# Decay-matrix construction moved to a log-domain mask and a per-chunk Exp with log-beta folded into the bias

A Trainium2 kernel in Tile, reviewed for correctness before it was run.

## The reference

~~~python
import numpy as np
import jax
import jax.numpy as jnp
def _softmax(x, axis=-1):
    return jax.nn.softmax(x, axis=axis)
def _gelu(x):
    return jax.nn.gelu(x, approximate=True)
def _silu(x):
    return jax.nn.silu(x)
def _sigmoid(x):
    return jax.nn.sigmoid(x)
def _layernorm(x, axis=-1, eps=1e-05):
    m = jnp.mean(x, axis=axis, keepdims=True)
    v = jnp.var(x, axis=axis, keepdims=True)
    return (x - m) / jnp.sqrt(v + eps)
def _scatter_add(tgt, idx, src, axis=0):
    return tgt.at[idx].add(src)
def _segment_sum(src, seg, n):
    return jax.ops.segment_sum(src, seg, n)
kernel_name = 'mk_prb_d1_jaxref_r4_efdf30'
def setup_inputs(seed: int=0):
    np.random.seed(seed)
    _w = jnp.asarray
    def _L0_attn_setup():
        import jax, jax.numpy as jnp
        import numpy as np
        H = 16
        DK = 128
        DV = 128
        HID = 512
        KS = 4
        def _causal_dwconv(x, w, b):
            xc = jnp.transpose(x, (0, 2, 1))
            out = jax.lax.conv_general_dilated(xc, w[:, None, :], window_strides=(1,), padding=[(KS - 1, 0)], feature_group_count=xc.shape[1], dimension_numbers=('NCH', 'OIH', 'NCH'))
            out = out + b[None, :, None]
            return jnp.transpose(out, (0, 2, 1))
        def _forward(x, Wq, Wk, Wv, Wa, ba, Wb, bb, Wg, Wo, qcw, qcb, kcw, kcb, vcw, vcb, ln_w, ln_b):
            B, T, _ = x.shape
            q = jax.nn.silu(_causal_dwconv(x @ Wq, qcw, qcb))
            k = jax.nn.silu(_causal_dwconv(x @ Wk, kcw, kcb))
            v = jax.nn.silu(_causal_dwconv(x @ Wv, vcw, vcb))
            q = q.reshape(B, T, H, DK)
            k = k.reshape(B, T, H, DK) * DK ** (-0.5)
            v = v.reshape(B, T, H, DV)
            alpha = jax.nn.sigmoid(x @ Wa + ba)
            beta = jax.nn.sigmoid(x @ Wb + bb)
            qT = jnp.transpose(q, (1, 0, 2, 3))
            kT = jnp.transpose(k, (1, 0, 2, 3))
            vT = jnp.transpose(v, (1, 0, 2, 3))
            aT = jnp.transpose(alpha, (1, 0, 2))
            bT = jnp.transpose(beta, (1, 0, 2))
            def step(S, inps):
                qt, kt, vt, at, bt = inps
                Sk = jnp.einsum('bhvk,bhk->bhv', S, kt)
                err = Sk - vt
                S = at[..., None, None] * S - bt[..., None, None] * (err[..., None] * kt[:, :, None, :])
                ot = jnp.einsum('bhvk,bhk->bhv', S, qt)
                return (S, ot)
            S0 = jnp.zeros((B, H, DV, DK), x.dtype)
            _, oT = jax.lax.scan(step, S0, (qT, kT, vT, aT, bT))
            o = jnp.transpose(oT, (1, 0, 2, 3))
            mu = jnp.mean(o, axis=-1, keepdims=True)
            var = jnp.mean(jnp.square(o - mu), axis=-1, keepdims=True)
            o = (o - mu) * jax.lax.rsqrt(var + 1e-05) * ln_w + ln_b
            g = jax.nn.sigmoid(x @ Wg).reshape(B, T, H, DV)
            o = (o * g).reshape(B, T, H * DV)
            return o @ Wo
        key = jax.random.key(seed)
        ks = jax.random.split(key, 16)
        s = 0.02
        inp = {'x': jax.random.normal(ks[0], (4, 512, HID), jnp.float32), 'Wq': jax.random.normal(ks[1], (HID, H * DK), jnp.float32) * s, 'Wk': jax.random.normal(ks[2], (HID, H * DK), jnp.float32) * s, 'Wv': jax.random.normal(ks[3], (HID, H * DV), jnp.float32) * s, 'Wa': jax.random.normal(ks[4], (HID, H), jnp.float32) * s, 'ba': jnp.zeros((H,), jnp.float32), 'Wb': jax.random.normal(ks[5], (HID, H), jnp.float32) * s, 'bb': jnp.zeros((H,), jnp.float32), 'Wg': jax.random.normal(ks[6], (HID, H * DV), jnp.float32) * s, 'Wo': jax.random.normal(ks[7], (H * DV, HID), jnp.float32) * s, 'qcw': jax.random.normal(ks[8], (H * DK, KS), jnp.float32) * 0.3, 'qcb': jnp.zeros((H * DK,), jnp.float32), 'kcw': jax.random.normal(ks[9], (H * DK, KS), jnp.float32) * 0.3, 'kcb': jnp.zeros((H * DK,), jnp.float32), 'vcw': jax.random.normal(ks[10], (H * DV, KS), jnp.float32) * 0.3, 'vcb': jnp.zeros((H * DV,), jnp.float32), 'ln_w': jnp.ones((DV,), jnp.float32), 'ln_b': jnp.zeros((DV,), jnp.float32)}
        return inp
    _L0_attn_in = _L0_attn_setup()
    def _L0_ffn_setup():
        import jax, jax.numpy as jnp
        import numpy as np
        E, H, I, TOPK = (16, 512, 352, 4)
        B, S = (2, 256)
        key = jax.random.key(seed)
        ks = jax.random.split(key, 6)
        hidden_states = jax.random.normal(ks[0], (B, S, H), dtype=jnp.float32)
        topk_idx = jax.random.randint(ks[1], (B, S, TOPK), 0, E)
        topk_weight = jax.random.uniform(ks[2], (B, S, TOPK), dtype=jnp.float32) / TOPK
        gate_weight = jax.random.normal(ks[3], (E, I, H), dtype=jnp.float32) * (1.0 / np.sqrt(H))
        up_weight = jax.random.normal(ks[4], (E, I, H), dtype=jnp.float32) * (1.0 / np.sqrt(H))
        down_weight = jax.random.normal(ks[5], (E, H, I), dtype=jnp.float32) * (1.0 / np.sqrt(I))
        return {'hidden_states': hidden_states, 'topk_idx': topk_idx, 'topk_weight': topk_weight, 'gate_weight': gate_weight, 'up_weight': up_weight, 'down_weight': down_weight}
    _L0_ffn_in = _L0_ffn_setup()
    _d = {'L0_attn_x': _L0_attn_in['x'], 'L0_attn_Wq': _L0_attn_in['Wq'], 'L0_attn_Wk': _L0_attn_in['Wk'], 'L0_attn_Wv': _L0_attn_in['Wv'], 'L0_attn_Wa': _L0_attn_in['Wa'], 'L0_attn_ba': _L0_attn_in['ba'], 'L0_attn_Wb': _L0_attn_in['Wb'], 'L0_attn_bb': _L0_attn_in['bb'], 'L0_attn_Wg': _L0_attn_in['Wg'], 'L0_attn_Wo': _L0_attn_in['Wo'], 'L0_attn_qcw': _L0_attn_in['qcw'], 'L0_attn_qcb': _L0_attn_in['qcb'], 'L0_attn_kcw': _L0_attn_in['kcw'], 'L0_attn_kcb': _L0_attn_in['kcb'], 'L0_attn_vcw': _L0_attn_in['vcw'], 'L0_attn_vcb': _L0_attn_in['vcb'], 'L0_attn_ln_w': _L0_attn_in['ln_w'], 'L0_attn_ln_b': _L0_attn_in['ln_b'], 'L0_ffn_topk_idx': _L0_ffn_in['topk_idx'], 'L0_ffn_topk_weight': _L0_ffn_in['topk_weight'], 'L0_ffn_gate_weight': _L0_ffn_in['gate_weight'], 'L0_ffn_up_weight': _L0_ffn_in['up_weight'], 'L0_ffn_down_weight': _L0_ffn_in['down_weight']}
    _x0 = _d['L0_attn_x']
    _d['L0_attn_x'] = jax.random.normal(jax.random.fold_in(jax.random.key(seed), 1), (2, 2048, 512), dtype=_x0.dtype)
    del _x0
    return _d
def reference(L0_attn_x, L0_attn_Wq, L0_attn_Wk, L0_attn_Wv, L0_attn_Wa, L0_attn_ba, L0_attn_Wb, L0_attn_bb, L0_attn_Wg, L0_attn_Wo, L0_attn_qcw, L0_attn_qcb, L0_attn_kcw, L0_attn_kcb, L0_attn_vcw, L0_attn_vcb, L0_attn_ln_w, L0_attn_ln_b, L0_ffn_topk_idx, L0_ffn_topk_weight, L0_ffn_gate_weight, L0_ffn_up_weight, L0_ffn_down_weight):
    def _L0_attn_ref(x, Wq, Wk, Wv, Wa, ba, Wb, bb, Wg, Wo, qcw, qcb, kcw, kcb, vcw, vcb, ln_w, ln_b):
        import jax, jax.numpy as jnp
        import numpy as np
        H = 16
        DK = 128
        DV = 128
        HID = 512
        KS = 4
        def _causal_dwconv(x, w, b):
            xc = jnp.transpose(x, (0, 2, 1))
            out = jax.lax.conv_general_dilated(xc, w[:, None, :], window_strides=(1,), padding=[(KS - 1, 0)], feature_group_count=xc.shape[1], dimension_numbers=('NCH', 'OIH', 'NCH'))
            out = out + b[None, :, None]
            return jnp.transpose(out, (0, 2, 1))
        def _forward(x, Wq, Wk, Wv, Wa, ba, Wb, bb, Wg, Wo, qcw, qcb, kcw, kcb, vcw, vcb, ln_w, ln_b):
            B, T, _ = x.shape
            q = jax.nn.silu(_causal_dwconv(x @ Wq, qcw, qcb))
            k = jax.nn.silu(_causal_dwconv(x @ Wk, kcw, kcb))
            v = jax.nn.silu(_causal_dwconv(x @ Wv, vcw, vcb))
            q = q.reshape(B, T, H, DK)
            k = k.reshape(B, T, H, DK) * DK ** (-0.5)
            v = v.reshape(B, T, H, DV)
            alpha = jax.nn.sigmoid(x @ Wa + ba)
            beta = jax.nn.sigmoid(x @ Wb + bb)
            qT = jnp.transpose(q, (1, 0, 2, 3))
            kT = jnp.transpose(k, (1, 0, 2, 3))
            vT = jnp.transpose(v, (1, 0, 2, 3))
            aT = jnp.transpose(alpha, (1, 0, 2))
            bT = jnp.transpose(beta, (1, 0, 2))
            def step(S, inps):
                qt, kt, vt, at, bt = inps
                Sk = jnp.einsum('bhvk,bhk->bhv', S, kt)
                err = Sk - vt
                S = at[..., None, None] * S - bt[..., None, None] * (err[..., None] * kt[:, :, None, :])
                ot = jnp.einsum('bhvk,bhk->bhv', S, qt)
                return (S, ot)
            S0 = jnp.zeros((B, H, DV, DK), x.dtype)
            _, oT = jax.lax.scan(step, S0, (qT, kT, vT, aT, bT))
            o = jnp.transpose(oT, (1, 0, 2, 3))
            mu = jnp.mean(o, axis=-1, keepdims=True)
            var = jnp.mean(jnp.square(o - mu), axis=-1, keepdims=True)
            o = (o - mu) * jax.lax.rsqrt(var + 1e-05) * ln_w + ln_b
            g = jax.nn.sigmoid(x @ Wg).reshape(B, T, H, DV)
            o = (o * g).reshape(B, T, H * DV)
            return o @ Wo
        return _forward(x, Wq, Wk, Wv, Wa, ba, Wb, bb, Wg, Wo, qcw, qcb, kcw, kcb, vcw, vcb, ln_w, ln_b)
    def _L0_ffn_ref(hidden_states, topk_idx, topk_weight, gate_weight, up_weight, down_weight):
        import jax, jax.numpy as jnp
        import numpy as np
        E, H, I, TOPK = (16, 512, 352, 4)
        B, S = (2, 256)
        b, s, h = hidden_states.shape
        n_tokens = b * s
        topk = topk_idx.shape[-1]
        x = hidden_states.reshape(n_tokens, h)
        flat_expert = topk_idx.reshape(-1)
        flat_weight = topk_weight.reshape(-1).astype(hidden_states.dtype)
        perm = jnp.argsort(flat_expert)
        tok = jnp.repeat(jnp.arange(n_tokens), topk)[perm]
        xs = x[tok]
        group_sizes = jnp.bincount(flat_expert, length=E).astype(jnp.int32)
        gate = jax.lax.ragged_dot(xs, jnp.swapaxes(gate_weight, 1, 2), group_sizes)
        up = jax.lax.ragged_dot(xs, jnp.swapaxes(up_weight, 1, 2), group_sizes)
        h_act = jax.nn.silu(gate) * up
        down = jax.lax.ragged_dot(h_act, jnp.swapaxes(down_weight, 1, 2), group_sizes)
        w_sorted = flat_weight[perm]
        out = jnp.zeros((n_tokens, h), hidden_states.dtype).at[tok].add(down * w_sorted[:, None])
        return out.reshape(b, s, h)
    x = L0_attn_x
    xn = _layernorm(x, axis=-1)
    x = x + _L0_attn_ref(xn, L0_attn_Wq, L0_attn_Wk, L0_attn_Wv, L0_attn_Wa, L0_attn_ba, L0_attn_Wb, L0_attn_bb, L0_attn_Wg, L0_attn_Wo, L0_attn_qcw, L0_attn_qcb, L0_attn_kcw, L0_attn_kcb, L0_attn_vcw, L0_attn_vcb, L0_attn_ln_w, L0_attn_ln_b) + _L0_ffn_ref(xn, L0_ffn_topk_idx, L0_ffn_topk_weight, L0_ffn_gate_weight, L0_ffn_up_weight, L0_ffn_down_weight)
    return x
_drawn_inputs = setup_inputs
def setup_inputs(seed=0):
    import zlib
    import numpy as np
    out = dict(_drawn_inputs(seed))
    spreads = {'L0_attn_ba': (0.0, 0.8),
     'L0_attn_bb': (0.0, 0.765),
     'L0_attn_qcb': (0.0, 0.1),
     'L0_attn_kcb': (0.0, 0.1),
     'L0_attn_vcb': (0.0, 0.1),
     'L0_attn_ln_w': (1.0, 0.2),
     'L0_attn_ln_b': (0.0, 0.1)}
    factors = {}
    for name, (base, spread) in spreads.items():
        noise = np.random.default_rng([zlib.crc32(name.encode()), seed]).standard_normal(out[name].shape)
        drawn = base * np.exp(spread * noise) if base else spread * noise
        out[name] = jnp.asarray(drawn.astype(out[name].dtype))
    for name, factor in factors.items():
        out[name] = (out[name] * factor).astype(out[name].dtype)
    return out
~~~

## The kernel before

This version passed the check below.

~~~python
from contextlib import ExitStack
import concourse.bass as bass
import concourse.tile as tile
from concourse import mybir
from concourse._compat import with_exitstack
F32 = mybir.dt.float32
I32 = mybir.dt.int32
AF = mybir.ActivationFunctionType
ALU = mybir.AluOpType
PSUM = bass.MemoryType.PSUM
DRAM = bass.MemoryType.DRAM
P = 128
NB, T, HID = 2, 2048, 512
H, D, KS = 16, 128, 4
C = 128
NC = T // C
BLK = 512
NBK = T // BLK
CB = BLK // C
NKT = HID // P
HG = 2
NP = H // HG
NHC = HG * NC
Q = 32
NQ = C // Q
NE, FI, TOPK, NFT = 16, 352, 4, 512
FT = [(0, 128), (128, 128), (256, 96)]
EPS = 1e-5
DW = C + 1
LEVELS = [32, 64]
K_ID, K_LE, K_LT, K_GT, K_ONE = range(5)
K_LVL = {n: 5 + i for i, n in enumerate(LEVELS)}
N_CONST = 5 + len(LEVELS)
@with_exitstack
def block_kernel(ctx, tc, x, wq, wk, wv, wg, wo, wa, wb, ba, bb, par, consts,
                 topk_idx, topk_w, gwT, uwT, dwT, out):
    nc = tc.nc
    cp = ctx.enter_context(tc.tile_pool(name="const", bufs=1))
    dp = ctx.enter_context(tc.tile_pool(name="spill", bufs=1, space=DRAM))
    ps_p = ctx.enter_context(tc.tile_pool(name="ps_p", bufs=2, space=PSUM))
    ps_l = ctx.enter_context(tc.tile_pool(name="ps_l", bufs=3, space=PSUM))
    ps_c = ctx.enter_context(tc.tile_pool(name="ps_c", bufs=3, space=PSUM))
    def bank(pool, tag):
        return pool.tile([P, 512], F32, tag=tag, name=tag)
    cst = cp.tile([P, N_CONST, P], F32)
    nc.sync.dma_start(out=cst, in_=consts.rearrange("p (n j) -> p n j", j=P))
    ident = cst[:, K_ID, :]
    def over(m, *dims):
        a = cst[:, m, :]
        return bass.AP(a.tensor, a.offset, [a.ap[0], *[(0, d) for d in dims], a.ap[1]])
    prm = cp.tile([P, 3 * H * (KS + 1) + 2], F32)
    nc.sync.dma_start(out=prm, in_=par)
    def tap(p, h, j):
        o = (p * H + h) * KS + j
        return prm[:, o:o + 1]
    def cbias(p, h):
        o = 3 * H * KS + p * H + h
        return prm[:, o:o + 1]
    lnh = cp.tile([P, 2], F32)
    nc.vector.tensor_scalar(lnh, prm[:, 3 * H * (KS + 1):], 0.5, None, ALU.mult)
    mhalf = cp.tile([P, 4], F32)
    nc.vector.memset(mhalf, -0.5)
    gtot = [cp.tile([P, NC, H], F32, tag=f"gtot{b}", name=f"gtot{b}") for b in range(NB)]
    gd0 = [cp.tile([P, NC, H], F32, tag=f"gd0{b}", name=f"gd0{b}") for b in range(NB)]
    gd1 = [cp.tile([P, NC, H], F32, tag=f"gd1{b}", name=f"gd1{b}") for b in range(NB)]
    halo = [[cp.tile([P, KS - 1], F32, tag=f"halo{p}{h}", name=f"halo{p}{h}") for h in range(HG)]
            for p in range(3)]
    xT_d = dp.tile([NBK, P, NKT * BLK], F32, name="xT_d")
    rows_d = [dp.tile([2, H, T], F32, name=f"rows_d{b}") for b in range(NB)]
    dec_d = [[[dp.tile([P, CB * HG * DW], F32, name=f"dec_d{b}_{p}_{k}") for k in range(NBK)]
              for p in range(NP)] for b in range(NB)]
    oT_d = [[dp.tile([P, H, C], F32, name=f"oT_d{b}_{c}") for c in range(NC)] for b in range(NB)]
    moe_d = [dp.tile([P, HID], F32, name=f"moe_d{c}") for c in range(NFT // P)]
    k_d = [[dp.tile([HG, P, BLK], F32, name=f"k_d{u}_{k}") for k in range(NBK)]
           for u in range(NB * NP)]
    aT_d = [dp.tile([P, NHC, C], F32, name=f"aT_d{u}") for u in range(NB * NP)]
    X_d = [dp.tile([2, HG, NQ, NC, Q * Q], F32, name=f"X_d{u}") for u in range(NB * NP)]
    xp = ctx.enter_context(tc.tile_pool(name="xT", bufs=5))
    ap = ctx.enter_context(tc.tile_pool(name="first", bufs=1))
    cvp = ctx.enter_context(tc.tile_pool(name="conv", bufs=3))
    xT = {}
    def conv_silu(ps, p, h0, h, blk, dst):
        raw = cvp.tile([P, KS - 1 + BLK], F32, tag="raw", name="raw")
        if blk == 0:
            nc.gpsimd.memset(raw[:, 0:KS - 1], 0.0)
        else:
            nc.gpsimd.tensor_copy(raw[:, 0:KS - 1], halo[p][h])
        nc.scalar.copy(raw[:, KS - 1:], ps)
        if blk < NBK - 1:
            nc.gpsimd.tensor_copy(halo[p][h], raw[:, BLK:])
        cv = cvp.tile([P, BLK], F32, tag="cv", name="cv")
        nc.scalar.activation(cv, ps, AF.Identity, bias=cbias(p, h0 + h), scale=tap(p, h0 + h, KS - 1))
        for j in range(KS - 2, -1, -1):
            nc.vector.scalar_tensor_tensor(
                cv, raw[:, j:j + BLK], tap(p, h0 + h, j), cv, ALU.mult, ALU.add)
        nc.scalar.activation(dst, cv, AF.Silu)
    def load_w(pool, tag, w, h0, name):
        t = pool.tile([P, NKT, HG * D], F32, tag=tag, name=name, bufs=1)
        nc.sync.dma_start(out=t, in_=w[:, h0 * D:(h0 + HG) * D].rearrange("(k p) f -> p k f", p=P))
        return t
    def proj(w, h, xt):
        ps = bank(ps_p, "p")
        for k in range(NKT):
            nc.tensor.matmul(ps, lhsT=w[:, k, h * D:(h + 1) * D], rhs=xt[:, k, :],
                             start=(k == 0), stop=(k == NKT - 1))
        return ps
    def first(u):
        b, hp = divmod(u, NP)
        h0 = hp * HG
        w = load_w(ap, "wk", wk, h0, f"wk{u}")
        for blk in range(NBK):
            xt = get_xT(b, blk)
            for h in range(HG):
                dec = ap.tile([P, CB, DW], F32, tag="decA", name="decA", bufs=2)
                nc.sync.dma_start(
                    out=dec, in_=dec_d[b][hp][blk][:, h * CB * DW:(h + 1) * CB * DW]
                    .rearrange("p (c j) -> p c j", c=CB))
                ps = proj(w, h, xt)
                kt = ap.tile([P, BLK], F32, tag="kf", name="kf", bufs=2)
                conv_silu(ps, 1, h0, h, blk, kt)
                nc.sync.dma_start(out=k_d[u][blk][h], in_=kt)
                yield
                pk = bank(ps_p, "p")
                for c in range(CB):
                    a = kt[:, c * C:(c + 1) * C]
                    nc.tensor.matmul(pk[:, c * C:(c + 1) * C], lhsT=a, rhs=a, start=True, stop=True)
                aT = ap.tile([P, CB, C], F32, tag="aTf", name="aTf", bufs=2)
                nc.vector.scalar_tensor_tensor(
                    aT, pk.rearrange("p (c j) -> p c j", c=CB), -1.0 / D, dec[:, :, 0:C],
                    ALU.mult, ALU.mult)
                o = h * NC + blk * CB
                nc.sync.dma_start(out=aT_d[u][:, o:o + CB, :], in_=aT)
                yield
        Y = ap.tile([P, Q, Q], F32, tag="Y", name="Y")
        for h in range(HG):
            for g in range(NQ):
                o = (h * NQ + g) * NC
                nc.sync.dma_start(
                    out=Y[o:o + NC], in_=aT_d[u][g * Q:(g + 1) * Q, h * NC:(h + 1) * NC,
                                                 g * Q:(g + 1) * Q].rearrange("j c i -> c j i"))
        yield
        for j in range(1, Q - 1):
            n = Q - 1 - j
            t = ap.tile([P, (Q // 2) * (Q // 2)], F32, tag="t", name="t")
            t = t[:, 0:n * j].rearrange("p (c i) -> p c i", i=n)
            col, row = Y[:, 0:j, j:j + 1], Y[:, j:j + 1, j + 1:]
            nc.gpsimd.tensor_tensor(
                t, bass.AP(col.tensor, col.offset, [col.ap[0], (Q, j), (0, n)]),
                bass.AP(row.tensor, row.offset, [row.ap[0], (0, j), (1, n)]), ALU.mult)
            nc.gpsimd.tensor_tensor(Y[:, 0:j, j + 1:], Y[:, 0:j, j + 1:], t, ALU.add)
            if j % 4 == 0:
                yield
        diag = Y[:, 0, 0:1]
        nc.gpsimd.memset(bass.AP(diag.tensor, diag.offset, [diag.ap[0], (Q + 1, Q)]), 1.0)
        X = ap.tile([P, Q, Q], F32, tag="X", name="X")
        nc.gpsimd.tensor_copy(X, Y.rearrange("p j i -> p i j"))
        for s, t in enumerate((X, Y)):
            nc.sync.dma_start(out=X_d[u][s].rearrange("h g c e -> (h g c) e"),
                              in_=t.rearrange("p i j -> p (i j)"))
        yield
    def get_xT(b, blk):
        if (b, blk) not in xT:
            t = xp.tile([P, NKT, BLK], F32, tag="xT", name=f"xT{b}_{blk}")
            nc.sync.dma_start(out=t, in_=xT_d[blk].rearrange("p (k t) -> p k t", k=NKT))
            xT[b, blk] = t
        return xT[b, blk]
    def dec_unit(pool, b, hp, blk, cin, beta):
        h0 = hp * HG
        row = pool.tile([P, HG, BLK], F32, tag="row", name="row")
        nc.sync.dma_start(
            out=row, in_=rows_d[b][0, h0:h0 + HG, blk * BLK:(blk + 1) * BLK].partition_broadcast(P))
        dec = pool.tile([P, HG * CB, DW], F32, tag="dec", name="dec")
        nc.gpsimd.memset(dec[:, :, 0:1], 0.0)
        for h in range(HG):
            for c in range(CB):
                ci = blk * CB + c
                nc.gpsimd.tensor_scalar(
                    row[:, h, c * C:(c + 1) * C], row[:, h, c * C:(c + 1) * C],
                    cin[:, ci, h0 + h:h0 + h + 1], 0.0, ALU.subtract, ALU.min)
        nc.scalar.activation(dec[:, :, 1:], row.rearrange("p h (c j) -> p (h c) j", c=CB), AF.Exp)
        for h in range(HG):
            for c in range(CB):
                ci, n = blk * CB + c, h * CB + c
                nc.vector.scalar_tensor_tensor(
                    dec[:, n, 1:], dec[:, n, 1:], beta[:, ci, h0 + h:h0 + h + 1], cst[:, K_LE, :],
                    ALU.mult, ALU.mult)
        nc.sync.dma_start(out=dec_d[b][hp][blk], in_=dec.rearrange("p c j -> p (c j)"))
    with ExitStack() as es:
        pre = es.enter_context(tc.tile_pool(name="pre", bufs=1))
        wab = pre.tile([P, NKT, 2 * H], F32, tag="wab", name="wab")
        nc.sync.dma_start(out=wab[:, :, 0:H], in_=wa.rearrange("(k p) h -> p k h", p=P))
        nc.sync.dma_start(out=wab[:, :, H:], in_=wb.rearrange("(k p) h -> p k h", p=P))
        bab = pre.tile([P, 2 * H], F32, tag="bab", name="bab")
        nc.sync.dma_start(out=bab[:, 0:H], in_=ba.partition_broadcast(P))
        nc.sync.dma_start(out=bab[:, H:], in_=bb.partition_broadcast(P))
        cin = [pre.tile([P, NC, H], F32, tag=f"cin{b}", name=f"cin{b}") for b in range(NB)]
        beta = [pre.tile([P, NC, H], F32, tag=f"beta{b}", name=f"beta{b}") for b in range(NB)]
        acc = pre.tile([P, NFT // P, HID], F32, tag="acc", name="acc")
        np_ = es.enter_context(tc.tile_pool(name="norm", bufs=2))
        def norm(b):
            psg = bank(ps_l, "l")
            for g in range(NBK):
                xin = [np_.tile([P, HID], F32, tag="xin", name="xin", bufs=5) for _ in range(CB)]
                for i in range(CB):
                    c = g * CB + i
                    nc.sync.dma_start(out=xin[i], in_=x[b, c * C:(c + 1) * C, :])
                mv = np_.tile([P, CB, 2], F32, tag="mv", name="mv")
                for i in range(CB):
                    st = np_.tile([P, 6], F32, tag="st", name="st")
                    nc.vector.bn_stats(st, xin[i])
                    nc.vector.bn_aggr(mv[:, i, :], st)
                ve = np_.tile([P, CB], F32, tag="ve", name="ve")
                nc.vector.tensor_scalar(ve, mv[:, :, 1], EPS, None, ALU.add)
                rs = np_.tile([P, CB], F32, tag="rs", name="rs")
                nc.gpsimd.tensor_tensor(rs, ve, mhalf[:, 0:CB], ALU.pow)
                if b == 0:
                    xt = xT[b, g] = xp.tile([P, NKT, BLK], F32, tag="xT", name=f"xT{b}_{g}")
                else:
                    xt = np_.tile([P, NKT, BLK], F32, tag="xt", name="xt", bufs=1)
                for i in range(CB):
                    c, ts = g * CB + i, slice(i * C, (i + 1) * C)
                    xn = np_.tile([P, HID], F32, tag="xn", name="xn")
                    nc.vector.tensor_scalar(
                        xn, xin[i], mv[:, i, 0:1], rs[:, i:i + 1], ALU.subtract, ALU.mult)
                    pt = bank(ps_c, "c")
                    for k in range(NKT):
                        nc.tensor.transpose(pt[:, k * P:(k + 1) * P], xn[:, k * P:(k + 1) * P], ident)
                    nc.scalar.copy(xt[:, :, ts], pt.rearrange("p (k t) -> p k t", k=NKT))
                    for k in range(NKT):
                        nc.tensor.matmul(
                            psg[:, c * 2 * H:(c + 1) * 2 * H], lhsT=xt[:, k, ts],
                            rhs=wab[:, k, :], start=(k == 0), stop=(k == NKT - 1))
                    yield
                if b > 0:
                    nc.sync.dma_start(out=xT_d[g].rearrange("p (k t) -> p k t", k=NKT), in_=xt)
            z = np_.tile([P, NC, 2 * H], F32, tag="z", name="z", bufs=1)
            nc.vector.tensor_tensor(
                z, psg.rearrange("p (c h) -> p c h", c=NC),
                bass.AP(bab.tensor, bab.offset, [bab.ap[0], (0, NC), bab.ap[1]]), ALU.add)
            az = np_.tile([P, NC, 2 * H], F32, tag="az", name="az", bufs=1)
            nc.vector.scalar_tensor_tensor(az, z, -1.0, z, ALU.mult, ALU.max)
            ez = np_.tile([P, NC, 2 * H], F32, tag="ez", name="ez", bufs=1)
            nc.scalar.activation(ez, az, AF.Exp, scale=-1.0)
            lg = np_.tile([P, NC, H], F32, tag="lg", name="lg", bufs=1)
            nc.scalar.activation(lg, ez[:, :, 0:H], AF.Ln, bias=1.0)
            la = np_.tile([P, NC, H], F32, tag="la", name="la")
            nc.vector.scalar_tensor_tensor(la, z[:, :, 0:H], 0.0, lg, ALU.min, ALU.subtract)
            den = np_.tile([P, NC, H], F32, tag="den", name="den")
            nc.vector.tensor_scalar(den, ez[:, :, H:], 1.0, None, ALU.add)
            nc.vector.reciprocal(den, den)
            nc.vector.scalar_tensor_tensor(beta[b], z[:, :, H:], 0.0, ez[:, :, H:], ALU.is_ge, ALU.max)
            nc.vector.tensor_tensor(beta[b], beta[b], den, ALU.mult)
            yield
            laf = la.rearrange("p c h -> p (c h)")
            two = np_.tile([P, 2, H, NC], F32, tag="two", name="two", bufs=1)
            for name, m in (("in", K_LE), ("ex", K_LT), ("sf", K_GT), ("to", K_ONE)):
                pc = bank(ps_c, "c")
                nc.tensor.matmul(pc[:, 0:NC * H], lhsT=cst[:, m, :], rhs=laf, start=True, stop=True)
                s = pc[:, 0:NC * H].rearrange("p (c h) -> p c h", c=NC)
                if name == "in":
                    nc.vector.tensor_copy(cin[b], s)
                    nc.vector.tensor_copy(two[:, 0].rearrange("p h c -> p c h"), s)
                    nc.scalar.activation(two[:, 1].rearrange("p h c -> p c h"), s, AF.Exp)
                elif name == "to":
                    nc.scalar.activation(gtot[b], s, AF.Exp)
                elif name == "ex":
                    nc.scalar.activation(gd0[b], s, AF.Exp)
                    nc.vector.tensor_scalar(gd0[b], gd0[b], -(D ** -0.5), None, ALU.mult)
                else:
                    sf = np_.tile([P, NC, H], F32, tag="sf", name="sf")
                    nc.scalar.activation(sf, s, AF.Exp)
                    nc.vector.scalar_tensor_tensor(
                        gd1[b], sf, D ** -0.5, beta[b], ALU.mult, ALU.mult)
            twof = two.rearrange("p s h c -> p (s h c)")
            for s in range(2):
                pt = bank(ps_c, "c")
                rt = np_.tile([P, 2, C], F32, tag="rt", name="rt")
                for i in range(2):
                    o = (2 * s + i) * P
                    nc.tensor.transpose(pt[:, i * C:(i + 1) * C], twof[:, o:o + P], ident)
                nc.scalar.copy(rt, pt[:, 0:2 * C].rearrange("p (i t) -> p i t", i=2))
                for i in range(2):
                    nc.sync.dma_start(
                        out=rows_d[b][s, 8 * i:8 * (i + 1), :].rearrange("h (c t) -> (h c) t", c=NC),
                        in_=rt[:, i, :])
            yield
        def drain(*gens):
            for g in gens:
                for _ in g:
                    pass
        drain(norm(0))
        ex = experts(tc, nc, bank, ps_p, ps_l, xT[0, 0], acc, moe_d, topk_idx, topk_w, gwT, uwT, dwT)
        def others():
            for blk in range(NBK):
                dec_unit(np_, 0, 0, blk, cin[0], beta[0])
                yield
            n1 = norm(1)
            for _ in n1:
                yield
            for b in range(NB):
                for hp in range(NP):
                    for blk in range(NBK):
                        if (b, hp) != (0, 0):
                            dec_unit(np_, b, hp, blk, cin[b], beta[b])
                            yield
        ot = others()
        f0 = first(0)
        for i, _ in enumerate(ex):
            for _ in range(2):
                next(ot, None)
            if i > 4:
                next(f0, None)
        drain(ot, f0)
    def bcast(a, n):
        return bass.AP(a.tensor, a.offset, [*a.ap, (0, n)])
    def v3(t):
        return t.rearrange("p (h j) -> p h j", h=HG)
    HW = HG * D
    def recurrence(b):
        with ExitStack() as es:
            bp = es.enter_context(tc.tile_pool(name=f"blk{b}", bufs=2, reuse_waits="tile"))
            k2 = es.enter_context(tc.tile_pool(name=f"chunk{b}", bufs=2, reuse_waits="tile"))
            iDs = [k2.tile([P, 2 * HG, C], F32, tag=f"iD{i}", name=f"iD{b}_{i}", bufs=1) for i in range(3)]
            for t in iDs:
                nc.gpsimd.memset(t, 0.0)
            blocks = [(b * NP + hp, blk) for hp in range(NP) for blk in range(NBK)]
            WS = (("wq", wq), ("wv", wv), ("wg", wg))
            ws, have, found, state = {}, {}, {}, {}
            def projection(n):
                u, blk = blocks[n]
                h0 = (u % NP) * HG
                if u not in ws:
                    ws[u] = [load_w(bp, tag, w, h0, f"{tag}{u}") for tag, w in WS]
                w = ws[u]
                decs, vs, gs = [], [], []
                for h in range(HG):
                    dec = bp.tile([P, CB, DW], F32, tag="decB", name="decB", bufs=4)
                    nc.sync.dma_start(
                        out=dec, in_=dec_d[b][u % NP][blk][:, h * CB * DW:(h + 1) * CB * DW]
                        .rearrange("p (c j) -> p c j", c=CB))
                    decs.append(dec)
                gin = bp.tile([P, HG, BLK], F32, tag="gin", name="gin", bufs=1)
                nc.sync.dma_start(
                    out=gin,
                    in_=rows_d[b][1, h0:h0 + HG, blk * BLK:(blk + 1) * BLK].partition_broadcast(P))
                kt = bp.tile([P, HG, BLK], F32, tag="k", name="k")
                nc.sync.dma_start(out=kt, in_=k_d[u][blk].rearrange("h p t -> p h t"))
                aT = bp.tile([P, HG, CB, C], F32, tag="aT", name="aT")
                nc.sync.dma_start(
                    out=aT, in_=aT_d[u].rearrange("p (h c) j -> p h c j", h=HG)
                    [:, :, blk * CB:(blk + 1) * CB, :])
                qt = bp.tile([P, HG, BLK], F32, tag="q", name="q")
                qg = bp.tile([P, HG, BLK], F32, tag="qg", name="qg")
                for h in range(HG):
                    ps = proj(w[0], h, xT[b, blk])
                    conv_silu(ps, 0, h0, h, blk, qt[:, h, :])
                    yield
                    ps = proj(w[1], h, xT[b, blk])
                    v = bp.tile([P, BLK], F32, tag="v", name="v", bufs=4)
                    conv_silu(ps, 2, h0, h, blk, v)
                    vs.append(v)
                    yield
                nc.gpsimd.tensor_tensor(qg, qt, gin, ALU.mult)
                for h in range(HG):
                    ps = proj(w[2], h, xT[b, blk])
                    g = bp.tile([P, BLK], F32, tag="g", name="g", bufs=4)
                    nc.scalar.activation(g, ps, AF.Tanh, scale=0.5)
                    gs.append(g)
                    yield
                if blk == NBK - 1 and n + 1 < len(blocks):
                    h2 = (u + 1) % NP * HG
                    ws[u + 1] = [load_w(bp, tag, w, h2, f"{tag}{u + 1}") for tag, w in WS]
                have[n] = (decs, kt, aT, qt, qg, vs, gs)
            def before(n, c):
                u, blk = blocks[n]
                hs = slice((u % NP) * HG, (u % NP) * HG + HG)
                decs, kt, aT, qt, _, vs, _ = have[n]
                ci, cs = blk * CB + c, slice(c * C, (c + 1) * C)
                iD = iDs[(n * CB + c) % len(iDs)]
                for g in range(NQ):
                    nc.sync.dma_start(
                        out=iD[g * Q:(g + 1) * Q, :, g * Q:(g + 1) * Q],
                        in_=X_d[u][:, :, g, ci, :].rearrange("s h (i j) -> i (s h) j", j=Q))
                iD = iD.rearrange("p (s h) j -> p s h j", s=2)
                pk = bank(ps_l, "l")
                for h in range(HG):
                    nc.tensor.matmul(pk[:, h * C:(h + 1) * C], lhsT=kt[:, h, cs], rhs=qt[:, h, cs],
                                     start=True, stop=True)
                pT = k2.tile([P, HG, C], F32, tag="pT", name="pT", bufs=3)
                for h in range(HG):
                    nc.vector.scalar_tensor_tensor(
                        pT[:, h, :], pk[:, h * C:(h + 1) * C], D ** -0.5, decs[h][:, c, 1:],
                        ALU.mult, ALU.mult)
                yield
                pkv = bank(ps_l, "l")
                for h in range(HG):
                    nc.tensor.transpose(pkv[:, h * D:(h + 1) * D], kt[:, h, cs], ident)
                    nc.tensor.transpose(pkv[:, HW + h * D:HW + (h + 1) * D], vs[h][:, cs], ident)
                kv = k2.tile([P, 2, HG, D], F32, tag="kv", name="kv")
                nc.scalar.copy(kv.rearrange("p s h j -> p (s h j)"), pkv)
                kg = k2.tile([P, HG, D], F32, tag="kg", name="kg", bufs=3)
                nc.gpsimd.tensor_tensor(kg, kv[:, 0], bcast(gd1[b][:, ci, hs], D), ALU.mult)
                yield
                for n_ in LEVELS:
                    last = n_ == LEVELS[-1]
                    px = bank(ps_l, "l")
                    for h in range(HG):
                        nc.tensor.matmul(px[:, h * C:(h + 1) * C], lhsT=aT[:, h, c, :],
                                         rhs=iD[:, 0, h, :], start=True, stop=True)
                    xs = k2.tile([P, HG, C], F32, tag="xs", name="xs")
                    nc.vector.tensor_tensor(xs, v3(px[:, 0:HW]), over(K_LVL[n_], HG), ALU.mult)
                    yield
                    pz = bank(ps_l, "l")
                    for h in range(HG):
                        if not last:
                            nc.tensor.matmul(pz[:, h * C:(h + 1) * C], lhsT=iD[:, 1, h, :],
                                             rhs=xs[:, h, :], start=True, stop=True)
                        nc.tensor.matmul(pz[:, HW + h * C:HW + (h + 1) * C], lhsT=xs[:, h, :],
                                         rhs=iD[:, 1, h, :], start=True, stop=True)
                    if last:
                        inv = k2.tile([P, HG, C], F32, tag="inv", name="inv", bufs=3)
                        nc.vector.tensor_tensor(inv, v3(pz[:, HW:]), iD[:, 1], ALU.add)
                    else:
                        i2 = k2.tile([P, 2, HG, C], F32, tag="i2", name="i2")
                        nc.vector.tensor_tensor(
                            i2.rearrange("p s h j -> p (s h) j"), pz.rearrange("p (s j) -> p s j", j=C),
                            iD.rearrange("p s h j -> p (s h) j"), ALU.add)
                        iD = i2
                    yield
                found[n, c] = (pT, kv, kg, inv)
            def after(n, c):
                u, blk = blocks[n]
                h0 = (u % NP) * HG
                _, kt, _, _, qg, _, gs = have[n]
                pT, kv, kg, inv = found.pop((n, c))
                ci, cs = blk * CB + c, slice(c * C, (c + 1) * C)
                S = state.get(u)
                if S is None:
                    r = kv[:, 1]
                else:
                    pq = bank(ps_c, "c")
                    for h in range(HG):
                        nc.tensor.matmul(pq[:, h * D:(h + 1) * D], lhsT=kt[:, h, cs], rhs=S[:, h, :],
                                         start=True, stop=True)
                    r = k2.tile([P, HG, D], F32, tag="r", name="r")
                    for h in range(HG):
                        nc.vector.scalar_tensor_tensor(
                            r[:, h, :], pq[:, h * D:(h + 1) * D], gd0[b][:, ci, h0 + h:h0 + h + 1],
                            kv[:, 1, h, :], ALU.mult, ALU.add)
                yield
                pw = bank(ps_c, "c")
                for h in range(HG):
                    nc.tensor.matmul(pw[:, h * D:(h + 1) * D], lhsT=inv[:, h, :], rhs=r[:, h, :],
                                     start=True, stop=True)
                w = k2.tile([P, HG, D], F32, tag="w", name="w")
                nc.scalar.copy(w, v3(pw[:, 0:HW]))
                yield
                pss = bank(ps_c, "c")
                for h in range(HG):
                    nc.tensor.matmul(pss[:, h * D:(h + 1) * D], lhsT=kg[:, h, :], rhs=w[:, h, :],
                                     start=True, stop=True)
                S2 = k2.tile([P, HG, D], F32, tag="S", name="S")
                if S is None:
                    nc.vector.tensor_copy(S2, v3(pss[:, 0:HW]))
                else:
                    for h in range(HG):
                        nc.vector.scalar_tensor_tensor(
                            S2[:, h, :], S[:, h, :], gtot[b][:, ci, h0 + h:h0 + h + 1],
                            pss[:, h * D:(h + 1) * D], ALU.mult, ALU.add)
                state[u] = S2
                po = bank(ps_c, "c")
                for h in range(HG):
                    nc.tensor.matmul(po[:, h * D:(h + 1) * D], lhsT=pT[:, h, :], rhs=w[:, h, :],
                                     start=True, stop=S is None)
                    if S is not None:
                        nc.tensor.matmul(po[:, h * D:(h + 1) * D], lhsT=qg[:, h, cs], rhs=S[:, h, :],
                                         start=False, stop=True)
                yield
                mv = k2.tile([P, HG, 2], F32, tag="mv", name="mv")
                for h in range(HG):
                    st = k2.tile([P, 6], F32, tag="st", name="st")
                    nc.vector.bn_stats(st, po[:, h * D:(h + 1) * D])
                    nc.vector.bn_aggr(mv[:, h, :], st)
                rs = k2.tile([P, HG], F32, tag="rs", name="rs")
                nc.gpsimd.tensor_scalar(rs, mv[:, :, 1], EPS, None, ALU.add)
                nc.gpsimd.tensor_tensor(rs, rs, mhalf[:, 0:HG], ALU.pow)
                o = k2.tile([P, HG, D], F32, tag="o", name="o")
                for h in range(HG):
                    nc.vector.tensor_scalar(o[:, h, :], po[:, h * D:(h + 1) * D], mv[:, h, 0:1],
                                            rs[:, h:h + 1], ALU.subtract, ALU.mult)
                yield
                pt = bank(ps_c, "c")
                for h in range(HG):
                    nc.tensor.transpose(pt[:, h * C:(h + 1) * C], o[:, h, :], ident)
                oT = k2.tile([P, HG, C], F32, tag="oT", name="oT")
                nc.scalar.activation(oT, v3(pt[:, 0:HW]), AF.Identity, bias=lnh[:, 1:2], scale=lnh[:, 0:1])
                for h in range(HG):
                    nc.vector.scalar_tensor_tensor(
                        oT[:, h, :], gs[h][:, cs], 1.0, oT[:, h, :], ALU.add, ALU.mult)
                nc.sync.dma_start(out=oT_d[b][ci][:, h0:h0 + HG, :], in_=oT)
                yield
            for _ in projection(0):
                pass
            steps = [(n, c) for n in range(len(blocks)) for c in range(CB)]
            nxt, fst = iter(()), iter(())
            for m, at in enumerate([*steps, None]):
                a = before(*at) if at else iter(())
                z = after(*steps[m - 1]) if m else iter(())
                if at:
                    n, c = at
                    u, blk = blocks[n]
                    if c == 0:
                        for _ in nxt:
                            pass
                        nxt = projection(n + 1) if n + 1 < len(blocks) else iter(())
                        if blk == 0:
                            for _ in fst:
                                pass
                            fst = first(u + 1) if u + 1 < NB * NP else iter(())
                for tick in range(6):
                    next(a, None)
                    next(z, None)
                    if tick in (1, 4):
                        next(nxt, None)
                    if tick in (0, 3) and at and (blk, c) != (0, 0):
                        next(fst, None)
                for g in (a, z):
                    for _ in g:
                        pass
            for _ in fst:
                pass
    def final(b):
        with tc.tile_pool(name=f"final{b}", bufs=2, reuse_waits="tile") as fp:
            wos = []
            for h in range(H):
                t = fp.tile([P, HID], F32, tag=f"wo{h}", name=f"wo{b}_{h}", bufs=1)
                nc.sync.dma_start(out=t, in_=wo[h * D:(h + 1) * D, :])
                wos.append(t)
            for c in range(NC):
                oT = fp.tile([P, H, C], F32, tag="oTf", name="oTf", bufs=3)
                nc.sync.dma_start(out=oT, in_=oT_d[b][c])
                xin = fp.tile([P, HID], F32, tag="xf", name="xf")
                nc.sync.dma_start(out=xin, in_=x[b, c * C:(c + 1) * C, :])
                if b == 0 and c < NFT // P:
                    me = fp.tile([P, HID], F32, tag="mf", name="mf")
                    nc.sync.dma_start(out=me, in_=moe_d[c])
                    nc.gpsimd.tensor_tensor(xin, xin, me, ALU.add)
                py = bank(ps_p, "p")
                for h in range(H):
                    nc.tensor.matmul(py, lhsT=oT[:, h, :], rhs=wos[h], start=(h == 0), stop=(h == H - 1))
                nc.vector.tensor_tensor(xin, py, xin, ALU.add)
                nc.sync.dma_start(out=out[b, c * C:(c + 1) * C, :], in_=xin)
    for b in range(NB):
        recurrence(b)
        final(b)
def experts(tc, nc, bank, ps_p, ps_m, xt, acc, moe_d, topk_idx, topk_w, gwT, uwT, dwT):
    nt = NFT // P
    with tc.tile_pool(name="moe", bufs=2) as mp:
        idx = mp.tile([P, nt, TOPK], I32, tag="idx", name="idx", bufs=1)
        nc.sync.dma_start(out=idx, in_=topk_idx.rearrange("(c p) k -> p c k", p=P))
        tw = mp.tile([P, nt, TOPK], F32, tag="tw", name="tw", bufs=1)
        nc.sync.dma_start(out=tw, in_=topk_w.rearrange("(c p) k -> p c k", p=P))
        idf = mp.tile([P, nt, TOPK], F32, tag="idf", name="idf", bufs=1)
        nc.vector.tensor_copy(idf, idx)
        we = mp.tile([P, NE, nt], F32, tag="we", name="we", bufs=1)
        for e in range(NE):
            sel = mp.tile([P, nt, TOPK], F32, tag="sel", name="sel")
            nc.vector.scalar_tensor_tensor(sel, idf, float(e), tw, ALU.is_equal, ALU.mult)
            nc.vector.tensor_reduce(we[:, e, :], sel, mybir.AxisListType.X, ALU.add)
        for e in range(NE):
            gw = mp.tile([P, NKT, FI], F32, tag="gw", name="gw")
            nc.sync.dma_start(out=gw, in_=gwT[e].rearrange("(k p) i -> p k i", p=P))
            uw = mp.tile([P, NKT, FI], F32, tag="uw", name="uw")
            nc.sync.dma_start(out=uw, in_=uwT[e].rearrange("(k p) i -> p k i", p=P))
            dw = mp.tile([P, len(FT), HID], F32, tag="dw", name="dw")
            nc.sync.dma_start(out=dw[:, 0:2, :], in_=dwT[e, 0:256, :].rearrange("(k p) o -> p k o", p=P))
            nc.sync.dma_start(out=dw[0:96, 2, :], in_=dwT[e, 256:352, :])
            act = mp.tile([P, len(FT), NFT], F32, tag="act", name="act")
            for i, (f0, fn) in enumerate(FT):
                pg = bank(ps_p, "p")
                pu = bank(ps_p, "p")
                for w, ps in ((gw, pg), (uw, pu)):
                    for k in range(NKT):
                        nc.tensor.matmul(ps[:fn, :], lhsT=w[:, k, f0:f0 + fn], rhs=xt[:, k, :],
                                         start=(k == 0), stop=(k == NKT - 1))
                sg = mp.tile([P, NFT], F32, tag="sg", name="sg")
                nc.scalar.activation(sg[:fn], pg[:fn, :], AF.Silu)
                nc.vector.tensor_tensor(act[:fn, i, :], sg[:fn], pu[:fn, :], ALU.mult)
                yield
            for c in range(nt):
                pd = bank(ps_m, "l")
                for i, (f0, fn) in enumerate(FT):
                    nc.tensor.matmul(pd, lhsT=act[:fn, i, c * P:(c + 1) * P], rhs=dw[:fn, i, :],
                                     start=(i == 0), stop=(i == len(FT) - 1))
                if e == 0:
                    nc.vector.tensor_scalar(acc[:, c, :], pd, we[:, e, c:c + 1], None, ALU.mult)
                else:
                    nc.vector.scalar_tensor_tensor(
                        acc[:, c, :], pd, we[:, e, c:c + 1], acc[:, c, :], ALU.mult, ALU.add)
            yield
        for c in range(nt):
            nc.sync.dma_start(out=moe_d[c], in_=acc[:, c, :])
def _constants():
    import numpy as np
    i = np.arange(P)
    row, col = i[:, None], i[None, :]
    m = np.zeros((N_CONST, P, P), np.float32)
    m[K_ID] = row == col
    m[K_LE] = row <= col
    m[K_LT] = row < col
    m[K_GT] = row > col
    m[K_ONE] = 1.0
    for n, at in K_LVL.items():
        m[at] = (row // (2 * n) == col // (2 * n)) & (row // n > col // n)
    return np.ascontiguousarray(m.transpose(1, 0, 2)).reshape(P, N_CONST * P)
def kernel(**inputs):
    import numpy as np
    import concourse.bacc as bacc
    from concourse.bass_utils import run_bass_kernel_spmd
    a = {k: np.asarray(v) for k, v in inputs.items()}
    g = {k[len("L0_attn_"):]: v for k, v in a.items() if k.startswith("L0_attn_")}
    f = {k[len("L0_ffn_"):]: v for k, v in a.items() if k.startswith("L0_ffn_")}
    taps = [g[n + "cw"].reshape(H, P, KS).transpose(1, 0, 2).reshape(P, H * KS) for n in "qkv"]
    biases = [g[n + "cb"].reshape(H, P).T for n in "qkv"]
    par = np.concatenate([*taps, *biases, g["ln_w"][:, None], g["ln_b"][:, None]], axis=1)
    arrays = {
        "x": g["x"], "wq": g["Wq"], "wk": g["Wk"], "wv": g["Wv"], "wg": g["Wg"], "wo": g["Wo"],
        "wa": g["Wa"], "wb": g["Wb"], "ba": g["ba"], "bb": g["bb"], "par": par, "consts": _constants(),
        "topk_idx": f["topk_idx"].reshape(NFT, TOPK), "topk_w": f["topk_weight"].reshape(NFT, TOPK),
        "gwT": f["gate_weight"].transpose(0, 2, 1), "uwT": f["up_weight"].transpose(0, 2, 1),
        "dwT": f["down_weight"].transpose(0, 2, 1),
    }
    arrays = {f"in_{k}": np.ascontiguousarray(v) for k, v in arrays.items()}
    nc = bacc.Bacc("TRN2", target_bir_lowering=False, num_devices=1)
    args = [nc.dram_tensor(k, v.shape, mybir.dt.from_np(v.dtype), kind="ExternalInput").ap()
            for k, v in arrays.items()]
    args.append(nc.dram_tensor("out", (NB, T, HID), F32, kind="ExternalOutput").ap())
    with tile.TileContext(nc) as tc:
        block_kernel(tc, *args)
    r = run_bass_kernel_spmd(nc, [arrays], core_ids=[0])
    return r.results[0]["out"]
~~~

## The change

The change builds the beta-weighted, causally masked decay tiles with fewer passes. `norm` now computes log-beta minus the inclusive cumulative log-alpha once per batch into `lbc`. `dec_unit` adds a constant mask holding 0 or -1e30 to the broadcast row, and one ScalarE Exp per chunk takes `lbc` as its per-partition bias. This removes the GpSimd subtract/min and the VectorE multiply by beta and mask. The second `rt` buffer is given up to pay for the wider `lg`.

~~~diff
--- before.py
+++ after.py
@@ -27,11 +27,11 @@
 FT = [(0, 128), (128, 128), (256, 96)]
 EPS = 1e-5
 DW = C + 1
 LEVELS = [32, 64]
-K_ID, K_LE, K_LT, K_GT, K_ONE = range(5)
-K_LVL = {n: 5 + i for i, n in enumerate(LEVELS)}
-N_CONST = 5 + len(LEVELS)
+K_ID, K_LE, K_LT, K_GT, K_ONE, K_NEG = range(6)
+K_LVL = {n: 6 + i for i, n in enumerate(LEVELS)}
+N_CONST = 6 + len(LEVELS)
 @with_exitstack
 def block_kernel(ctx, tc, x, wq, wk, wv, wg, wo, wa, wb, ba, bb, par, consts,
                  topk_idx, topk_w, gwT, uwT, dwT, out):
     nc = tc.nc
@@ -163,28 +163,22 @@
             t = xp.tile([P, NKT, BLK], F32, tag="xT", name=f"xT{b}_{blk}")
             nc.sync.dma_start(out=t, in_=xT_d[blk].rearrange("p (k t) -> p k t", k=NKT))
             xT[b, blk] = t
         return xT[b, blk]
-    def dec_unit(pool, b, hp, blk, cin, beta):
+    def dec_unit(pool, b, hp, blk, lbc):
         h0 = hp * HG
         row = pool.tile([P, HG, BLK], F32, tag="row", name="row")
         nc.sync.dma_start(
             out=row, in_=rows_d[b][0, h0:h0 + HG, blk * BLK:(blk + 1) * BLK].partition_broadcast(P))
         dec = pool.tile([P, HG * CB, DW], F32, tag="dec", name="dec")
         nc.gpsimd.memset(dec[:, :, 0:1], 0.0)
+        rows = row.rearrange("p h (c j) -> p (h c) j", c=CB)
+        nc.vector.tensor_tensor(rows, rows, over(K_NEG, HG * CB), ALU.add)
         for h in range(HG):
             for c in range(CB):
                 ci = blk * CB + c
-                nc.gpsimd.tensor_scalar(
-                    row[:, h, c * C:(c + 1) * C], row[:, h, c * C:(c + 1) * C],
-                    cin[:, ci, h0 + h:h0 + h + 1], 0.0, ALU.subtract, ALU.min)
-        nc.scalar.activation(dec[:, :, 1:], row.rearrange("p h (c j) -> p (h c) j", c=CB), AF.Exp)
-        for h in range(HG):
-            for c in range(CB):
-                ci, n = blk * CB + c, h * CB + c
-                nc.vector.scalar_tensor_tensor(
-                    dec[:, n, 1:], dec[:, n, 1:], beta[:, ci, h0 + h:h0 + h + 1], cst[:, K_LE, :],
-                    ALU.mult, ALU.mult)
+                nc.scalar.activation(dec[:, h * CB + c, 1:], row[:, h, c * C:(c + 1) * C], AF.Exp,
+                                     bias=lbc[:, ci, h0 + h:h0 + h + 1])
         nc.sync.dma_start(out=dec_d[b][hp][blk], in_=dec.rearrange("p c j -> p (c j)"))
     with ExitStack() as es:
         pre = es.enter_context(tc.tile_pool(name="pre", bufs=1))
         wab = pre.tile([P, NKT, 2 * H], F32, tag="wab", name="wab")
@@ -192,9 +186,9 @@
         nc.sync.dma_start(out=wab[:, :, H:], in_=wb.rearrange("(k p) h -> p k h", p=P))
         bab = pre.tile([P, 2 * H], F32, tag="bab", name="bab")
         nc.sync.dma_start(out=bab[:, 0:H], in_=ba.partition_broadcast(P))
         nc.sync.dma_start(out=bab[:, H:], in_=bb.partition_broadcast(P))
-        cin = [pre.tile([P, NC, H], F32, tag=f"cin{b}", name=f"cin{b}") for b in range(NB)]
+        lbc = [pre.tile([P, NC, H], F32, tag=f"lbc{b}", name=f"lbc{b}") for b in range(NB)]
         beta = [pre.tile([P, NC, H], F32, tag=f"beta{b}", name=f"beta{b}") for b in range(NB)]
         acc = pre.tile([P, NFT // P, HID], F32, tag="acc", name="acc")
         np_ = es.enter_context(tc.tile_pool(name="norm", bufs=2))
         def norm(b):
@@ -240,12 +234,14 @@
             az = np_.tile([P, NC, 2 * H], F32, tag="az", name="az", bufs=1)
             nc.vector.scalar_tensor_tensor(az, z, -1.0, z, ALU.mult, ALU.max)
             ez = np_.tile([P, NC, 2 * H], F32, tag="ez", name="ez", bufs=1)
             nc.scalar.activation(ez, az, AF.Exp, scale=-1.0)
-            lg = np_.tile([P, NC, H], F32, tag="lg", name="lg", bufs=1)
-            nc.scalar.activation(lg, ez[:, :, 0:H], AF.Ln, bias=1.0)
+            lg = np_.tile([P, NC, 2 * H], F32, tag="lg", name="lg", bufs=1)
+            nc.scalar.activation(lg, ez, AF.Ln, bias=1.0)
             la = np_.tile([P, NC, H], F32, tag="la", name="la")
-            nc.vector.scalar_tensor_tensor(la, z[:, :, 0:H], 0.0, lg, ALU.min, ALU.subtract)
+            nc.vector.scalar_tensor_tensor(la, z[:, :, 0:H], 0.0, lg[:, :, 0:H], ALU.min, ALU.subtract)
+            nc.vector.scalar_tensor_tensor(
+                lbc[b], z[:, :, H:], 0.0, lg[:, :, H:], ALU.min, ALU.subtract)
             den = np_.tile([P, NC, H], F32, tag="den", name="den")
             nc.vector.tensor_scalar(den, ez[:, :, H:], 1.0, None, ALU.add)
             nc.vector.reciprocal(den, den)
             nc.vector.scalar_tensor_tensor(beta[b], z[:, :, H:], 0.0, ez[:, :, H:], ALU.is_ge, ALU.max)
@@ -257,9 +253,9 @@
                 pc = bank(ps_c, "c")
                 nc.tensor.matmul(pc[:, 0:NC * H], lhsT=cst[:, m, :], rhs=laf, start=True, stop=True)
                 s = pc[:, 0:NC * H].rearrange("p (c h) -> p c h", c=NC)
                 if name == "in":
-                    nc.vector.tensor_copy(cin[b], s)
+                    nc.vector.tensor_tensor(lbc[b], lbc[b], s, ALU.subtract)
                     nc.vector.tensor_copy(two[:, 0].rearrange("p h c -> p c h"), s)
                     nc.scalar.activation(two[:, 1].rearrange("p h c -> p c h"), s, AF.Exp)
                 elif name == "to":
                     nc.scalar.activation(gtot[b], s, AF.Exp)
@@ -273,9 +269,9 @@
                         gd1[b], sf, D ** -0.5, beta[b], ALU.mult, ALU.mult)
             twof = two.rearrange("p s h c -> p (s h c)")
             for s in range(2):
                 pt = bank(ps_c, "c")
-                rt = np_.tile([P, 2, C], F32, tag="rt", name="rt")
+                rt = np_.tile([P, 2, C], F32, tag="rt", name="rt", bufs=1)
                 for i in range(2):
                     o = (2 * s + i) * P
                     nc.tensor.transpose(pt[:, i * C:(i + 1) * C], twof[:, o:o + P], ident)
                 nc.scalar.copy(rt, pt[:, 0:2 * C].rearrange("p (i t) -> p i t", i=2))
@@ -291,18 +287,18 @@
         drain(norm(0))
         ex = experts(tc, nc, bank, ps_p, ps_l, xT[0, 0], acc, moe_d, topk_idx, topk_w, gwT, uwT, dwT)
         def others():
             for blk in range(NBK):
-                dec_unit(np_, 0, 0, blk, cin[0], beta[0])
+                dec_unit(np_, 0, 0, blk, lbc[0])
                 yield
             n1 = norm(1)
             for _ in n1:
                 yield
             for b in range(NB):
                 for hp in range(NP):
                     for blk in range(NBK):
                         if (b, hp) != (0, 0):
-                            dec_unit(np_, b, hp, blk, cin[b], beta[b])
+                            dec_unit(np_, b, hp, blk, lbc[b])
                             yield
         ot = others()
         f0 = first(0)
         for i, _ in enumerate(ex):
@@ -609,8 +605,9 @@
     m[K_LE] = row <= col
     m[K_LT] = row < col
     m[K_GT] = row > col
     m[K_ONE] = 1.0
+    m[K_NEG] = np.where(row <= col, 0.0, -1e30)
     for n, at in K_LVL.items():
         m[at] = (row // (2 * n) == col // (2 * n)) & (row // n > col // n)
     return np.ascontiguousarray(m.transpose(1, 0, 2)).reshape(P, N_CONST * P)
 def kernel(**inputs):
~~~

## The check

The check is the build for the chip, then a run in the instruction-level simulator with its race detector on. The run must end, and the outputs must be finite and agree with the reference within bounds. The ways it can end:

A. it passes
B. a data race: two accesses to the same memory (SBUF, PSUM or DRAM) that nothing orders, a PSUM bank conflict among them
C. a semaphore race: a wait that different increments can meet, or an increment or clear that is not ordered with a wait and can change what the wait sees
D. deadlock or hang: instructions wait on each other for ever, whether the build finds the cycle, the simulator stops, or the run times out
E. NaN or inf turns up in an output or on the way
F. wrong values: finite, but they differ from the reference by more than the check allows
G. a read of memory that was never written or still holds another tile's data, or an access out of bounds
H. the build refuses the kernel: no space, an operand or instruction that the hardware rules do not allow, or a check of the builder such as low-precision accumulation
I. the chip stops the program with an error

## The review, before the run

**SBUF space (least trusted).** The tightest phase has const, xT, first, conv, pre, norm and moe open together. Bytes per partition, with each tile rounded up to 32:
- const: 11488, with `cst` now 8×512 = 4096
- xT: 5×8192 = 40960
- first: 25664
- conv: 12384
- pre: 12928
- norm: 56640
- moe: 51776

The total is 211840. The Trainium skill's SBUF page puts the usable size near 208 KiB, which is 212992.

Against the old version, `cst` grows by 512, `lg` grows by 1024 and `rt` with `bufs=1` gives back 1024. The net is +512, leaving about 1,000 bytes. With 64-byte rounding the total is 212608, which still fits. `lbc` replaces `cin` at the same size. The recurrence phase is near 200 KB and has room.

**Index and shape.** `K_NEG` takes slot 5 and `K_LVL` starts at 6. `N_CONST` is 8 on both host and device, so `consts.rearrange("p (n j) -> p n j", j=P)` matches. `over(K_NEG, HG * CB)` is [128, 8, 128], the same shape as `rows`. The `lg` and `z` halves `[:, :, H:]` are [128, 16, 16], matching `lbc[b]`. Each bias slice is [P, 1] fp32.

**Mask orientation.** Partition p is the source time and column j the target time. `np.where(row <= col, 0.0, -1e30)` keeps p ≤ j, the same set as the old `K_LE` multiply. Column 0 of `dec` is still zeroed, so the shifted view `dec[:, :, 0:C]` in `first` stays strictly causal.

**Overflow and NaN.** For p > j, row minus cin can be several hundred positive, but the mask is added before the Exp. The argument is therefore about -1e30, finite, and gives 0. For p ≤ j the argument is a sum of log-alphas plus log-beta, at most about 0, so losing the `min` cannot overflow. Log-beta is `min(z, 0) - ln(1 + exp(-|z|))`, stable for either sign.

**Precision.** `lbc` rounds at the magnitude of the chunk's cumulative log-alpha, a few hundred at worst. That is about 3e-5 absolute in the exponent. The old difference used sums of the same size. Only the diagonal loses its exact cancellation, which is small.

**Ordering of `lbc`.** VectorE writes it, then updates it in place with `nc.vector.tensor_tensor(lbc[b], lbc[b], s, ALU.subtract)`, with one PSUM input. Every `dec_unit` for b=0 follows `drain(norm(0))`. Those for b=1 follow the complete `for _ in n1`. Dependencies are tracked per tile.

**`row` and `dec` reuse.** `row` goes from DMA write to in-place VectorE add to eight ScalarE reads. `dec` gets a GpSimd memset of column 0 and eight disjoint ScalarE writes, which cover columns 1–128 of all eight blocks. One DMA then reads it all. Two engines writing disjoint parts of a recycled tile already occurs with `raw` in `conv_silu`, so the reuse waits handle that form. No byte of `dec` is left unwritten.

**`rt` with one buffer.** The second ScalarE copy waits for the two DMAs of the first `rt`. Those DMAs depend only on the first copy, which comes earlier in code order. The next batch repeats the pattern. There is no cycle, only a short stall.

**PSUM.** Banks and allocation order are unchanged. The `in` bank still has two VectorE readers and one ScalarE reader, as before. The cumsum matmuls still use `K_LE`, `K_LT`, `K_GT` and `K_ONE`.

**Leftovers.** `beta` is still needed for `gd1`, and `den` still feeds it. No reference to `cin` remains. There are no hand-written semaphores, so there are no counts to match.

Chances: A 0.88, B 0.01, C 0.005, D 0.015, E 0.01, F 0.02, G 0.01, H 0.045, I 0.005.

Forecast: A

## The result

The version passed the check. It also gave the right result on a Trainium2 chip.

## An earlier try

An earlier version of this change produced NaN or inf:

~~~text
NonfiniteError: dt.float32@row_1434_set+512:[[1024, 128], [1, 128]]_acted has 91 nonfinite elements, 0.555419921875%
~~~

From that version to this one:

~~~diff
--- before.py
+++ after.py
@@ -28,9 +28,9 @@
 EPS = 1e-5
 DW = C + 1
 LEVELS = [32, 64]
-K_ID, K_LE, K_LT, K_GT, K_ONE = range(5)
-K_LVL = {n: 5 + i for i, n in enumerate(LEVELS)}
-N_CONST = 5 + len(LEVELS)
+K_ID, K_LE, K_LT, K_GT, K_ONE, K_NEG = range(6)
+K_LVL = {n: 6 + i for i, n in enumerate(LEVELS)}
+N_CONST = 6 + len(LEVELS)
 @with_exitstack
 def block_kernel(ctx, tc, x, wq, wk, wv, wg, wo, wa, wb, ba, bb, par, consts,
                  topk_idx, topk_w, gwT, uwT, dwT, out):
@@ -164,21 +164,20 @@
             nc.sync.dma_start(out=t, in_=xT_d[blk].rearrange("p (k t) -> p k t", k=NKT))
             xT[b, blk] = t
         return xT[b, blk]
-    def dec_unit(pool, b, hp, blk, lbc, beta):
+    def dec_unit(pool, b, hp, blk, lbc):
         h0 = hp * HG
         row = pool.tile([P, HG, BLK], F32, tag="row", name="row")
         nc.sync.dma_start(
             out=row, in_=rows_d[b][0, h0:h0 + HG, blk * BLK:(blk + 1) * BLK].partition_broadcast(P))
         dec = pool.tile([P, HG * CB, DW], F32, tag="dec", name="dec")
         nc.gpsimd.memset(dec[:, :, 0:1], 0.0)
+        rows = row.rearrange("p h (c j) -> p (h c) j", c=CB)
+        nc.vector.tensor_tensor(rows, rows, over(K_NEG, HG * CB), ALU.add)
         for h in range(HG):
             for c in range(CB):
-                ci, n = blk * CB + c, h * CB + c
-                nc.scalar.activation(dec[:, n, 1:], row[:, h, c * C:(c + 1) * C], AF.Exp,
+                ci = blk * CB + c
+                nc.scalar.activation(dec[:, h * CB + c, 1:], row[:, h, c * C:(c + 1) * C], AF.Exp,
                                      bias=lbc[:, ci, h0 + h:h0 + h + 1])
-                nc.vector.scalar_tensor_tensor(
-                    dec[:, n, 1:], dec[:, n, 1:], beta[:, ci, h0 + h:h0 + h + 1], cst[:, K_LE, :],
-                    ALU.min, ALU.mult)
         nc.sync.dma_start(out=dec_d[b][hp][blk], in_=dec.rearrange("p c j -> p (c j)"))
     with ExitStack() as es:
         pre = es.enter_context(tc.tile_pool(name="pre", bufs=1))
@@ -271,7 +270,7 @@
             twof = two.rearrange("p s h c -> p (s h c)")
             for s in range(2):
                 pt = bank(ps_c, "c")
-                rt = np_.tile([P, 2, C], F32, tag="rt", name="rt")
+                rt = np_.tile([P, 2, C], F32, tag="rt", name="rt", bufs=1)
                 for i in range(2):
                     o = (2 * s + i) * P
                     nc.tensor.transpose(pt[:, i * C:(i + 1) * C], twof[:, o:o + P], ident)
@@ -289,7 +288,7 @@
         ex = experts(tc, nc, bank, ps_p, ps_l, xT[0, 0], acc, moe_d, topk_idx, topk_w, gwT, uwT, dwT)
         def others():
             for blk in range(NBK):
-                dec_unit(np_, 0, 0, blk, lbc[0], beta[0])
+                dec_unit(np_, 0, 0, blk, lbc[0])
                 yield
             n1 = norm(1)
             for _ in n1:
@@ -298,7 +297,7 @@
                 for hp in range(NP):
                     for blk in range(NBK):
                         if (b, hp) != (0, 0):
-                            dec_unit(np_, b, hp, blk, lbc[b], beta[b])
+                            dec_unit(np_, b, hp, blk, lbc[b])
                             yield
         ot = others()
         f0 = first(0)
@@ -607,6 +606,7 @@
     m[K_LT] = row < col
     m[K_GT] = row > col
     m[K_ONE] = 1.0
+    m[K_NEG] = np.where(row <= col, 0.0, -1e30)
     for n, at in K_LVL.items():
         m[at] = (row // (2 * n) == col // (2 * n)) & (row // n > col // n)
     return np.ascontiguousarray(m.transpose(1, 0, 2)).reshape(P, N_CONST * P)
~~~

## Why

**The Exp argument decides this one.** The earlier try ran `nc.scalar.activation(dec[:, n, 1:], row[:, h, c * C:(c + 1) * C], AF.Exp, ...)` on the unmasked row, with `lbc` as bias. Only afterwards did it apply `ALU.min` with beta and `ALU.mult` with `cst[:, K_LE, :]`.

The tool message locates the fault. The pattern `[[1024, 128], [1, 128]]` has the partition step of `row`, since HG * BLK = 1024. Offset 512 is h = 1, c = 0. The suffix `_acted` marks the activation's result, and 91 of 16384 elements is the printed 0.555 percent.

For p > j the argument is log-beta plus a sum of negated log-alphas over the steps between j and p, which is positive and grows with p - j. Float32 exp overflows near 88.7. A mean log-alpha near -0.77 reaches that at a distance of about 115, and a corner triangle of side 13 holds exactly 91 elements. The message does not print positions, so the corner is a reckoning.

The `min` and the zero mask would have turned each inf into 0, but too late: the simulator refuses the inf where it is produced.

The final version runs `nc.vector.tensor_tensor(rows, rows, over(K_NEG, HG * CB), ALU.add)` before any Exp of that call. Masked elements enter the Exp at about -1e30 and come out as 0. For p <= j the argument is log-beta plus non-positive terms, apart from rounding, so dropping the `min` is harmless.

**Mask table.** `m[K_NEG] = np.where(row <= col, 0.0, -1e30)` keeps the same half as `K_LE`. With the comparison flipped, the overflowing half would have stayed unmasked. Had `K_LVL` still started at 5, the loop that fills the level masks would have overwritten slot 5 with zeros and ones, with the same overflow. Both slips are not run.

**`lbc`.** VectorE writes it, then updates it with `nc.vector.tensor_tensor(lbc[b], lbc[b], s, ALU.subtract)`. Every `dec_unit` that reads it is traced later: after `drain(norm(0))` for batch 0, after `for _ in n1` for batch 1. Tile derives the waits from that order. Tracing a read of `lbc[b]` before the subtraction would have taken it without the cumulative sum (not run).

**`row` and `dec`.** Per call, `row` goes from the DMA to one VectorE add to eight ScalarE reads. `dec` gets column 0 from `nc.gpsimd.memset(dec[:, :, 0:1], 0.0)` and columns 1 to 128 of all eight blocks from the activations. The spill DMA therefore reads no unwritten byte.

**Space.** The tightest phase counts to 211840 bytes per partition with 32-byte padding. The earlier try had a `cst` 512 smaller and a second `rt` of 1024, hence 212352, and it got as far as simulation. The final version needs 512 fewer. Keeping two `rt` buffers would have given 212864, right at the edge of about 208 KiB (not run).

With `bufs=1`, the second copy into `rt` waits for DMAs that depend only on the first copy, which comes earlier in code order, so no cycle forms.

**Not settled:** whether `rt` really had to lose its buffer, how large the numerical margin is, and whether the change saves time.

## On a chip

The chip run gave the right result, so the simulator's verdict held there for these inputs. One point a simulator pass alone would leave is ScalarE's own Exp at arguments near -1e30; the Trainium skill's page on ScalarE activation tables sends inputs beyond the table's range to a saturation cubic, and the chip run bears this case out.

## The review in hindsight

The forecast was right. The deciding step is in "Overflow and NaN": "For p > j, row minus cin can be several hundred positive, but the mask is added before the Exp." That is the difference that matters between the earlier try, which masked after the Exp and produced inf, and this version. The later sentence on p ≤ j closed the other half by showing why the `min` could go.

The place given least trust was SBUF space. By the review's own method of counting, the earlier try held 512 bytes more and still reached the simulator, so that margin proved adequate. The place where a run actually broke was the Exp argument.

## What to carry to other kernels

When a mask moves across an exponential, check the range of the argument in the half that will be thrown away. A clamp or a zero mask applied after the Exp does not keep the inf from being produced: it already exists when the activation writes its result, and the simulator refuses it there. Here -1e30 added before the Exp gave zeros with no inf on the way; check that such a constant outweighs the largest argument and that the sum stays finite. When a constant slot is inserted, check that every later index and the host table moved with it.
